# Carrying the score, max and exp pipeline across the batch boundary, with a two-unit Vector lead and re-spaced side pieces

A Trainium2 kernel in raw Bass, reviewed for correctness before it was run.

## The reference

~~~python
import numpy as np
import jax
import jax.numpy as jnp
def _softmax(x, axis=-1):
    return jax.nn.softmax(x, axis=axis)
def _gelu(x):
    return jax.nn.gelu(x, approximate=True)
def _silu(x):
    return jax.nn.silu(x)
def _sigmoid(x):
    return jax.nn.sigmoid(x)
def _layernorm(x, axis=-1, eps=1e-05):
    m = jnp.mean(x, axis=axis, keepdims=True)
    v = jnp.var(x, axis=axis, keepdims=True)
    return (x - m) / jnp.sqrt(v + eps)
def _scatter_add(tgt, idx, src, axis=0):
    return tgt.at[idx].add(src)
def _segment_sum(src, seg, n):
    return jax.ops.segment_sum(src, seg, n)
kernel_name = 'mk_adj_preln_d1_adj_r2_a94aad'
def setup_inputs(seed: int=0):
    np.random.seed(seed)
    _w = jnp.asarray
    def _rec_inputs():
        import jax
        import jax.numpy as jnp
        _gk = jax.random.key(seed)
        x = 7.22e-05 + 1 * jax.random.normal(jax.random.fold_in(_gk, 1), (8, 1024, 512), jnp.float32)
        _a = jax.random.bernoulli(jax.random.fold_in(_gk, 2), 0.015625, (8, 1024, 1024))
        _a = jnp.logical_or(_a, jnp.swapaxes(_a, -1, -2))
        _a = jnp.logical_or(_a, jnp.eye(1024, dtype=bool))
        _af = _a.astype(jnp.float32)
        _af = _af * jax.random.uniform(jax.random.fold_in(_gk, 3), (8, 1024, 1024), jnp.float32, 0.05, 4.42607)
        adj = _af
        return (x, adj)
    x, adj = _rec_inputs()
    def _L0_gnn_setup():
        import jax, jax.numpy as jnp
        import numpy as np
        NUM_HEADS = 16
        key = jax.random.key(seed)
        ks = jax.random.split(key, 7)
        B, N, D = (16, 256, 512)
        return {'x': jax.random.normal(ks[0], (B, N, D), dtype=jnp.float32), 'spatial_encoding': jax.random.normal(ks[1], (B, N, N), dtype=jnp.float32), 'edge_encoding': jax.random.normal(ks[2], (B, N, N), dtype=jnp.float32), 'Wq': jax.random.normal(ks[3], (D, D), dtype=jnp.float32) * D ** (-0.5), 'Wk': jax.random.normal(ks[4], (D, D), dtype=jnp.float32) * D ** (-0.5), 'Wv': jax.random.normal(ks[5], (D, D), dtype=jnp.float32) * D ** (-0.5), 'Wo': jax.random.normal(ks[6], (D, D), dtype=jnp.float32) * D ** (-0.5)}
    _L0_gnn_all = _L0_gnn_setup()
    _L0_gnn_in = {k: v for k, v in _L0_gnn_all.items() if k in ('Wq', 'Wk', 'Wv', 'Wo')}
    del _L0_gnn_all
    return {'x': x, 'adj': adj, 'L0_gnn_Wq': _L0_gnn_in['Wq'], 'L0_gnn_Wk': _L0_gnn_in['Wk'], 'L0_gnn_Wv': _L0_gnn_in['Wv'], 'L0_gnn_Wo': _L0_gnn_in['Wo']}
def reference(x, adj, L0_gnn_Wq, L0_gnn_Wk, L0_gnn_Wv, L0_gnn_Wo):
    import jax
    import jax.numpy as jnp
    def _L0_gnn_ref(x, spatial_encoding, edge_encoding, Wq, Wk, Wv, Wo):
        import jax, jax.numpy as jnp
        import numpy as np
        NUM_HEADS = 16
        B, N, D = x.shape
        H = NUM_HEADS
        hd = D // H
        scale = D ** (-0.5)
        def split_heads(t):
            return t.reshape(B, N, H, hd).transpose(0, 2, 1, 3)
        q = split_heads(x @ Wq.T)
        k = split_heads(x @ Wk.T)
        v = split_heads(x @ Wv.T)
        bias = (spatial_encoding + edge_encoding)[:, None]
        a = jnp.einsum('bhnd,bhmd->bhnm', q, k) * scale + bias
        row_nonzero = jnp.any(a != 0, axis=-1, keepdims=True)
        a = jnp.where(row_nonzero, a, -jnp.inf)
        p = jax.nn.softmax(a, axis=-1)
        p = jnp.where(jnp.isnan(p), 0.0, p)
        o = jnp.einsum('bhnm,bhmd->bhnd', p, v)
        o = o.transpose(0, 2, 1, 3).reshape(B, N, D)
        return o @ Wo.T
    h = jnp.maximum(_layernorm(x, axis=-1), 0.0)
    x = x + _L0_gnn_ref(h, adj, adj, L0_gnn_Wq, L0_gnn_Wk, L0_gnn_Wv, L0_gnn_Wo)
    return x
_drawn_inputs = setup_inputs
def setup_inputs(seed=0):
    import zlib
    import numpy as np
    out = dict(_drawn_inputs(seed))
    spreads = {}
    factors = {'L0_gnn_Wq': 3.331, 'L0_gnn_Wk': 3.282}
    for name, (base, spread) in spreads.items():
        noise = np.random.default_rng([zlib.crc32(name.encode()), seed]).standard_normal(out[name].shape)
        drawn = base * np.exp(spread * noise) if base else spread * noise
        out[name] = jnp.asarray(drawn.astype(out[name].dtype))
    for name, factor in factors.items():
        out[name] = (out[name] * factor).astype(out[name].dtype)
    return out
~~~

## The kernel before

This version passed the check below.

~~~python
from contextlib import ExitStack
import numpy as np
import concourse.bass as bass
from concourse import mybir
ALU = mybir.AluOpType
ACT = mybir.ActivationFunctionType
AX = mybir.AxisListType
F32 = mybir.dt.float32
F32R = mybir.dt.float32r
I32 = mybir.dt.int32
P = 128
B, N, D, HEADS = 8, 1024, 512, 16
HD = D // HEADS
HPG = P // HD
G = HEADS // HPG
NT = N // P
MC = N // P
DC = D // P
HALF = N // 2
UPG = NT * HPG
U = G * UPG
PAIR = 2 * HPG
NP = U // PAIR
LEAF = 64
EPS = 1e-5
NEWTON = 3
RSQRT_BITS = float(0x5F3759DF)
QSCALE = float(D) ** -0.5 / 2.0
HI, LO = 0, 1
PRODUCTS = ((HI, HI), (HI, LO), (LO, HI))
PROJECT = ((2, "k", 0), (5, "k", 1), (18, "q", 0), (21, "q", 1),
           (23, "v", 0), (25, "vt", 0), (27, "v", 1), (29, "vt", 1))
SIDE = [(g * UPG + s, kind, g + 1, i) for g in range(G - 1) for s, kind, i in PROJECT]
LAST = (G - 1) * UPG
SIDE += [(LAST + 2 * t, "ln", G, t) for t in range(NT)]
SIDE += [(LAST + s, kind, G, i) for s, kind, i in (
    (15, "out", 0), (17, "k", 0), (18, "out", 1), (19, "k", 1), (21, "q", 0), (23, "q", 1),
    (25, "out", 2), (26, "out", 3), (30, "out", 4), (31, "out", 5))]
SIDE += [(U, kind, G, i) for kind, i in (
    ("v", 0), ("vt", 0), ("v", 1), ("vt", 1), ("out", 6), ("out", 7))]
SIDE += [(PAIR * (n + 1), "r", 0, n) for n in range(NP)]
SIDE.sort(key=lambda s: (s[0], s[1] != "r"))
FIRST = [(0, "ln", 0, t) for t in range(NT)] + [(0, kind, 0, i) for _, kind, i in PROJECT]
SPLIT = ("k", "q", "ln")
N_SIDE, N_FIRST = len(SIDE), len(FIRST)
N_SPLIT = sum(s[1] in SPLIT for s in SIDE)
N_FIRST_SPLIT = sum(s[1] in SPLIT for s in FIRST)
STACKS = 4 * HPG
def at_slot(slot):
    for n, (at, kind, g, i) in enumerate(SIDE):
        if at == slot:
            yield n, sum(t[1] in SPLIT for t in SIDE[:n]), kind, g, i
def first_pieces():
    for n, (_, kind, g, i) in enumerate(FIRST):
        yield n, sum(t[1] in SPLIT for t in FIRST[:n]), kind, g, i
def number(kind, g, i):
    return next(n for n, s in enumerate(SIDE) if s[1:] == (kind, g, i))
def unit(u):
    g, s = divmod(u, UPG)
    return g, s // HPG, s % HPG
WEIGHTS = ("k", "q", "v")
def weight_load(kind, g):
    return len(WEIGHTS) * g + WEIGHTS.index(kind)
def adj_attention_block(nc, x, adj, wq, wk, wv, wo, y):
    with ExitStack() as ctx:
        def sb(name, shape, dt=F32):
            return ctx.enter_context(nc.sbuf_tensor(name, shape, dt))
        def sem(name):
            return ctx.enter_context(nc.semaphore(name))
        w_split = nc.dram_tensor("w_split", [3, G, P, 2 * DC * P], F32, kind="Internal").ap()
        o_split = nc.dram_tensor("o_split", [2, G, P, N], F32, kind="Internal").ap()
        ident = sb("ident", [P, P])
        hT = [sb("hT_hi", [P, DC, N], F32R), sb("hT_lo", [P, DC, N], F32R)]
        w_proj = sb("w_proj", [P, 2, 2, DC, P], F32R)
        w_out = sb("w_out", [P, 2, DC, D], F32R)
        qf = sb("qf", [P, 2, HALF], F32R)
        kf = sb("kf", [P, 2, HALF], F32R)
        vTh = sb("vTh", [P, HALF])
        q_stack = sb("q_stack", [P, HPG, N], F32R)
        k_stack = sb("k_stack", [P, 2, HPG, N], F32R)
        v_sb = sb("v_sb", [P, 2, MC, P])
        adj_sb = sb("adj_sb", [P, 2, N])
        neg_a = sb("neg_a", [P, 2, N])
        prob = sb("prob", [P, 2, N])
        probT = sb("probT", [P, HPG, MC, 2 * P])
        x_ln = sb("x_ln", [P, 2, D])
        x_res = sb("x_res", [P, 2, D])
        o_norm = sb("o_norm", [P, 2 * P])
        recT = sb("recT", [P, 2 * P])
        o_hl = sb("o_hl", [P, 2, 2 * P], F32R)
        o_in = sb("o_in", [P, 2, 2, G, P], F32R)
        tree = sb("tree", [P, 512 + 256 + 128])
        leaf = sb("leaf", [P, 2, PAIR, LEAF])
        neg_max = sb("neg_max", [P, 2, PAIR])
        neg_sum = sb("neg_sum", [P, PAIR])
        nonzero = sb("nonzero", [P, PAIR])
        rec_sum = sb("rec_sum", [P, PAIR])
        rec = sb("rec", [P, PAIR])
        row_sum = sb("row_sum", [P, 2, PAIR])
        rec_rep = sb("rec_rep", [P, 2, HPG, HD])
        bn = sb("bn", [P, 6])
        mean_var = sb("mean_var", [P, 2])
        var_eps, rstd, newton = sb("var_eps", [P, 1]), sb("rstd", [P, 1]), sb("newton", [P, 1])
        ps = ctx.enter_context(nc.psum_tensor("ps", [P, 8, HALF], F32))
        side = ps[:, 7, :]
        heads_out = ps[:, 6, 0:2 * P]
        s_apart = sem("waits_carried_apart")
        s_zero, s_ident = sem("ident_zeroed"), sem("ident_ready")
        s_wload = [sem(f"weights_loaded_{i}") for i in range(4)]
        s_wt, s_whi, s_wlo = sem("weights_turned"), sem("weights_hi"), sem("weights_lo")
        s_wst = sem("weights_stored")
        s_adj = [sem("adj_loaded_0"), sem("adj_loaded_1")]
        s_x = [sem("x_ln_loaded_0"), sem("x_ln_loaded_1")]
        s_xr = [sem("x_res_loaded_0"), sem("x_res_loaded_1")]
        s_wp = [sem("w_proj_loaded_0"), sem("w_proj_loaded_1")]
        s_oin = [sem("o_in_loaded_0"), sem("o_in_loaded_1")]
        s_kst = sem("k_stacked")
        s_qst = [sem("q_stacked_0"), sem("q_stacked_1")]
        s_qk, s_max, s_exp = sem("scores_ready"), sem("max_ready"), sem("probs_ready")
        s_tree1, s_leaf = sem("scores_read_by_gpsimd"), sem("leaf_ready")
        s_tree = sem("tree_step")
        s_turn = sem("probs_turned")
        s_copy = [sem("first_half_copied"), sem("second_half_copied")]
        s_rr, s_rstep = sem("rec_rep_ready"), sem("rec_step")
        s_pv = sem("heads_ready")
        s_norm, s_ohi, s_olo = sem("o_norm_ready"), sem("o_hi_ready"), sem("o_lo_ready")
        s_ost = sem("o_stored")
        s_piece, s_hi, s_evac = sem("piece_ready"), sem("piece_hi"), sem("piece_evacuated")
        s_bn, s_mv, s_ve, s_guess = sem("bn_ready"), sem("mean_var_ready"), sem("var_eps_ready"), sem("rstd_guessed")
        s_newton, s_xn = sem("newton_step"), sem("xn_ready")
        s_y = [sem("y_stored_0"), sem("y_stored_1")]
        w_dram = (wk, wq, wv, wo)
        w_stage = [hT[0][:].rearrange("p c (h e) -> p (c h) e", h=2), hT[1][:].rearrange("p c (h e) -> p (c h) e", h=2),
                   k_stack[:, 0].rearrange("p c (h e) -> p (c h) e", h=2), w_out[:].rearrange("p s c e -> p (s c) e")]
        w_raw = probT[:].rearrange("p h c n -> p (h c n)").rearrange("p (w o d) -> p w o d", w=4, o=DC)
        block = ctx.enter_context(nc.Block())
        def pieces_before(b):
            return 0 if b is None else N_FIRST + b * N_SIDE
        def splits_before(b):
            return 0 if b is None else N_FIRST_SPLIT + b * N_SPLIT
        def groups_before(b):
            return 0 if b is None else b * G
        def norms_before(b):
            return 0 if b is None else NT + b * NT
        def apart(eng):
            eng.sem_inc(s_apart, 1)
        @block.sync
        def _(sp):
            def load_weights(load):
                g, which = divmod(load, len(WEIGHTS))
                sp.dma_start(w_proj[:, load % 2].rearrange("p s c e -> p (s c e)").bitcast(F32),
                             w_split[which, g % G]).then_inc(s_wp[load % 2], 16)
            def stack(kind, g, half):
                cols = slice(half * HALF, (half + 1) * HALF)
                for h in range(HPG):
                    dims = slice(h * HD, (h + 1) * HD)
                    for r in range(4):
                        rows = slice(r * HD, (r + 1) * HD)
                        if kind == "k":
                            sp.dma_start(k_stack[rows, g % 2, h, cols].bitcast(F32),
                                         kf[dims, r % 2, :].bitcast(F32)).then_inc(s_kst, 16)
                        else:
                            sp.dma_start(q_stack[rows, h, cols].bitcast(F32),
                                         qf[dims, r // 2, :].bitcast(F32)).then_inc(s_qst[half], 16)
            def load_x(b, t):
                sp.dma_start(x_ln[:, t % 2, :], x[b, t * P:(t + 1) * P, :]).then_inc(s_x[t % 2], 16)
            def load_adj(b, t):
                sp.dma_start(adj_sb[:, t % 2, :], adj[b, t * P:(t + 1) * P, :]).then_inc(s_adj[t % 2], 16)
            def store_heads(b, n):
                cols = slice((n % 4) * 2 * P, (n % 4 + 1) * 2 * P)
                sp.wait_ge(s_ohi, b * NP + n + 1)
                apart(sp)
                sp.wait_ge(s_olo, b * NP + n + 1)
                apart(sp)
                sp.dma_start(o_split[:, n // 4, :, cols].rearrange("s p n -> p s n"),
                             o_hl[:].bitcast(F32)).then_inc(s_ost, 16)
            def load_out_inputs(b, t):
                rows = slice(t * P, (t + 1) * P)
                if t >= 2:
                    sp.wait_ge(s_y[t % 2], 16 * (b * (NT // 2) + t // 2))
                    apart(sp)
                sp.dma_start(x_res[:, t % 2, :], x[b, rows, :]).then_inc(s_xr[t % 2], 16)
                sp.wait_ge(s_ost, 16 * (b * NP + (G - 1) * 4 + t // 2 + 1))
                apart(sp)
                for part in (HI, LO):
                    sp.dma_start(o_in[:, t % 2, part].bitcast(F32), o_split[part, :, :, rows].rearrange("g p n -> p g n")
                                 ).then_inc(s_oin[t % 2], 16)
            def after_piece(b, xb, n, kind, g, i):
                done = pieces_before(b) + n + 1
                if kind == "ln" and i + 2 < NT:
                    sp.wait_ge(s_piece, done)
                    apart(sp)
                    load_x(xb, i + 2)
                if kind == "k" or (kind == "q" and (i == 0 or b is None)):
                    if b is not None and kind == "q":
                        sp.wait_ge(s_qk, b * U + (g - 1) * UPG + UPG // 2)
                        apart(sp)
                    sp.wait_ge(s_evac, done)
                    apart(sp)
                    stack(kind, g, i)
                if kind in WEIGHTS and i == 1:
                    sp.wait_ge(s_piece, done)
                    apart(sp)
                    load_weights(weight_load(kind, g) + 2)
                if kind == "out":
                    sp.wait_ge(s_evac, done)
                    apart(sp)
                    sp.dma_start(y[b, i * P:(i + 1) * P, :], x_res[:, i % 2, :]).then_inc(s_y[i % 2], 16)
            for i, w in enumerate(w_dram):
                sp.dma_start(w_raw[:, i], w.rearrange("(o p) d -> p o d", p=P)).then_inc(s_wload[i], 16)
            load_x(0, 0)
            load_x(0, 1)
            load_adj(0, 0)
            for i in range(len(WEIGHTS)):
                sp.wait_ge(s_whi, DC * (i + 1))
                sp.wait_ge(s_wlo, DC * (i + 1))
                for g in range(G):
                    sp.dma_start(w_split[i, g].rearrange("p (s e) -> p s e", e=P),
                                 w_stage[i][:, :, g * P:(g + 1) * P].bitcast(F32)).then_inc(s_wst, 16)
            sp.wait_ge(s_wst, 16 * len(WEIGHTS) * G)
            load_weights(0)
            load_weights(1)
            for n, _, kind, g, i in first_pieces():
                after_piece(None, 0, n, kind, g, i)
            with sp.Fori(0, B) as b:
                nb = (b + 1) % B
                for u in range(U):
                    g, s = divmod(u, UPG)
                    if s % HPG == 0:
                        t = u // HPG + 1
                        if u:
                            sp.wait_ge(s_max, b * U + u)
                            apart(sp)
                        load_adj(b if t < NT * G else nb, t % NT)
                    if u > 0:
                        for n, _, kind, pg, i in at_slot(u - 1):
                            after_piece(b, nb, n, kind, pg, i)
                    if s == UPG - 1:
                        sp.wait_ge(s_qk, b * U + (g + 1) * UPG)
                        apart(sp)
                        sp.wait_ge(s_evac, pieces_before(b) + number("q", g + 1, 1) + 1)
                        apart(sp)
                        stack("q", g + 1, 1)
                    if u >= PAIR + 3 and (u - 3) % PAIR == 0:
                        store_heads(b, (u - 3) // PAIR - 1)
                    if u in (LAST - 4, LAST - 3):
                        load_x(nb, u - LAST + 4)
                    for t, at in ((0, 12), (1, 12), (2, 20), (3, 21), (4, 28), (5, 29)):
                        if u == LAST + at:
                            load_out_inputs(b, t)
                for n, _, kind, pg, i in at_slot(U - 1):
                    after_piece(b, nb, n, kind, pg, i)
                store_heads(b, NP - 1)
                load_out_inputs(b, NT - 2)
                load_out_inputs(b, NT - 1)
                for n, _, kind, pg, i in at_slot(U):
                    after_piece(b, nb, n, kind, pg, i)
                for i in range(2):
                    sp.wait_ge(s_y[i], 16 * (b * (NT // 2) + NT // 2))
                    apart(sp)
            for i in range(2):
                sp.wait_ge(s_y[i], 16 * B * NT // 2)
                apart(sp)
                sp.wait_ge(s_wp[i], 16 * (B * G * len(WEIGHTS) // 2 + (3 if i == 0 else 2)))
                apart(sp)
            sp.wait_ge(s_adj[0], 16 * (B * G * NT // 2 + 1))
            apart(sp)
        @block.gpsimd
        def _(pool):
            def rstd_of(k):
                pool.wait_ge(s_guess, k + 1)
                for step in range(NEWTON):
                    done = (k * NEWTON + step) * 4
                    pool.tensor_tensor(newton[:], rstd[:], rstd[:], ALU.mult).then_inc(s_newton, 1)
                    pool.wait_ge(s_newton, done + 1)
                    pool.tensor_tensor(newton[:], newton[:], var_eps[:], ALU.mult).then_inc(s_newton, 1)
                    pool.wait_ge(s_newton, done + 2)
                    apart(pool)
                    pool.tensor_scalar(newton[:], newton[:], -0.5, 1.5, ALU.mult, ALU.add).then_inc(s_newton, 1)
                    pool.wait_ge(s_newton, done + 3)
                    pool.tensor_tensor(rstd[:], rstd[:], newton[:], ALU.mult).then_inc(s_newton, 1)
                    if step + 1 < NEWTON:
                        pool.wait_ge(s_newton, done + 4)
            pool.memset(ident[:], 0.0).then_inc(s_zero, 1)
            pool.wait_ge(s_zero, 1)
            pool.affine_select(out=ident[:], in_=ident[:], compare_op=ALU.not_equal, fill=1.0, base=0,
                               pattern=[[-1, P]], channel_multiplier=1).then_inc(s_ident, 1)
            for t in range(NT):
                rstd_of(t)
            with pool.Fori(0, B) as b:
                for u in range(U):
                    n = u // PAIR
                    done = b * U + u
                    pool.wait_ge(s_max, done + 1)
                    pool.tensor_tensor(tree[:, 0:512], neg_a[:, u % 2, 0:512], neg_a[:, u % 2, 512:1024],
                                       ALU.add).then_inc(s_tree1, 1)
                    pool.wait_ge(s_tree1, done + 1)
                    pool.tensor_tensor(tree[:, 512:768], tree[:, 0:256], tree[:, 256:512],
                                       ALU.add).then_inc(s_tree, 1)
                    pool.wait_ge(s_tree, done * 2 + 1)
                    pool.tensor_tensor(tree[:, 768:896], tree[:, 512:640], tree[:, 640:768],
                                       ALU.add).then_inc(s_tree, 1)
                    pool.wait_ge(s_tree, done * 2 + 2)
                    pool.tensor_tensor(leaf[:, n % 2, u % PAIR, :], tree[:, 768:832], tree[:, 832:896],
                                       ALU.add).then_inc(s_leaf, 1)
                    if u >= LAST - 1 and (u - LAST) % 2 and (u - LAST + 1) // 2 < NT:
                        rstd_of(norms_before(b) + (u - LAST + 1) // 2)
        @block.tensor
        def _(pe):
            def scores(b, u):
                g, t, h = unit(u)
                if u >= 2:
                    pe.wait_ge(s_max, b * U + u - 1)
                if u % UPG == 0:
                    pe.wait_ge(s_kst, 16 * 2 * STACKS * (b * G + g + 1))
                    pe.wait_ge(s_qst[0], 16 * STACKS * (b * G + g + 1))
                if u % UPG == UPG // 2:
                    pe.wait_ge(s_qst[1], 16 * STACKS * (b * G + g + 1))
                for half in range(2):
                    mm = pe.matmul(ps[:, 2 * (u % 2) + half, :], q_stack[:, h, t * P:(t + 1) * P],
                                   k_stack[:, g % 2, h, half * HALF:(half + 1) * HALF], start=True, stop=True)
                mm.then_inc(s_qk, 1)
            def turn_probs(b, u):
                pe.wait_ge(s_exp, b * U + u + 1)
                for half in range(2):
                    if u:
                        pe.wait_ge(s_copy[half], b * U + u)
                    for c in range(4):
                        mm = pe.transpose(ps[:, 4 + half, c * P:(c + 1) * P],
                                          prob[:, u % 2, (4 * half + c) * P:(4 * half + c + 1) * P], ident[:])
                    mm.then_inc(s_turn, 1)
            def times_v(b, n):
                g = n // 4
                if n:
                    pe.wait_ge(s_norm, b * NP + n)
                pe.wait_ge(s_copy[0], b * U + PAIR * (n + 1))
                pe.wait_ge(s_copy[1], b * U + PAIR * (n + 1))
                pe.wait_ge(s_evac, pieces_before(b) + (number("vt", g, 1) + 1 if g else 0))
                for c in range(MC):
                    for h in range(HPG):
                        mm = pe.matmul(ps[h * HD:(h + 1) * HD, 6, 0:2 * P], v_sb[:, g % 2, c, h * HD:(h + 1) * HD],
                                       probT[:, h, c, :], start=(c == 0), stop=(c == MC - 1))
                mm.then_inc(s_pv, 1)
            def piece(b, n, kind, g, i):
                if n or b is not None:
                    pe.wait_ge(s_evac, pieces_before(b) + n)
                if kind in WEIGHTS:
                    load = weight_load(kind, g)
                    if i == 0:
                        loads = 0 if b is None else b * (G * len(WEIGHTS) // 2)
                        pe.wait_ge(s_wp[load % 2], 16 * (loads + load // 2 + 1))
                    for k, (c, (pw, ph)) in enumerate((c, p) for c in range(DC) for p in PRODUCTS):
                        mm = pe.matmul(side, w_proj[:, load % 2, pw, c, :], hT[ph][:, c, i * HALF:(i + 1) * HALF],
                                       start=(k == 0), stop=(k == DC * len(PRODUCTS) - 1))
                elif kind == "vt":
                    for c in range(4):
                        mm = pe.transpose(side[:, c * P:(c + 1) * P], vTh[:, c * P:(c + 1) * P], ident[:])
                elif kind == "ln":
                    pe.wait_ge(s_xn, norms_before(b) + i + 1)
                    for c in range(DC):
                        mm = pe.transpose(side[:, c * P:(c + 1) * P], x_ln[:, i % 2, c * P:(c + 1) * P], ident[:])
                elif kind == "r":
                    pe.wait_ge(s_rr, b * NP + i + 1)
                    for j in range(2):
                        mm = pe.transpose(side[:, j * P:(j + 1) * P],
                                          rec_rep[:, j].rearrange("p h d -> p (h d)"), ident[:])
                else:
                    pe.wait_ge(s_oin[i % 2], 32 * (b * (NT // 2) + i // 2 + 1))
                    for k, (c, (po, pw)) in enumerate((c, p) for c in range(G) for p in PRODUCTS):
                        mm = pe.matmul(side, o_in[:, i % 2, po, c, :], w_out[:, pw, c, :],
                                       start=(k == 0), stop=(k == G * len(PRODUCTS) - 1))
                mm.then_inc(s_piece, 1)
            pe.wait_ge(s_ident, 1)
            for k in range(4 * DC):
                w, ic = divmod(k, DC)
                if ic == 0:
                    pe.wait_ge(s_wload[w], 16)
                if k >= 4:
                    pe.wait_ge(s_wlo, k - 3)
                for oc in range(DC):
                    mm = pe.transpose(ps[:, k % 4, oc * P:(oc + 1) * P],
                                      w_raw[:, w, oc, ic * P:(ic + 1) * P], ident[:])
                mm.then_inc(s_wt, 1)
            pe.wait_ge(s_wlo, 4 * DC)
            for n, _, kind, g, i in first_pieces():
                piece(None, n, kind, g, i)
            with pe.Fori(0, B) as b:
                scores(b, 0)
                scores(b, 1)
                for u in range(U):
                    if u + 2 < U:
                        scores(b, u + 2)
                    turn_probs(b, u)
                    if u and u % PAIR == 0:
                        times_v(b, u // PAIR - 1)
                    for n, _, kind, g, i in at_slot(u):
                        piece(b, n, kind, g, i)
                times_v(b, NP - 1)
                for n, _, kind, g, i in at_slot(U):
                    piece(b, n, kind, g, i)
        @block.scalar
        def _(act):
            def probs(b, u):
                n = u // PAIR
                act.wait_ge(s_max, b * U + u + 1)
                if u >= 2:
                    act.wait_ge(s_turn, (b * U + u - 1) * 2)
                act.activation(prob[:, u % 2, :], neg_a[:, u % 2, :], ACT.Exp,
                               bias=neg_max[:, n % 2, u % PAIR:u % PAIR + 1], scale=-1.0,
                               accum_out=row_sum[:, n % 2, u % PAIR:u % PAIR + 1]).then_inc(s_exp, 1)
            def copy_turned(b, u):
                _, t, h = unit(u)
                act.wait_ge(s_turn, (b * U + u) * 2 + 1)
                if u >= PAIR:
                    act.wait_ge(s_pv, b * NP + u // PAIR)
                act.copy(probT[:, h, 0:4, (t % 2) * P:(t % 2 + 1) * P],
                         ps[:, 4, :].rearrange("p (c n) -> p c n", n=P)).then_inc(s_copy[0], 1)
            def split_hi(b, n, m, kind, g, i):
                if kind not in SPLIT:
                    return
                act.wait_ge(s_piece, pieces_before(b) + n + 1)
                if kind == "k":
                    if b is not None or i:
                        act.wait_ge(s_kst, 16 * STACKS * (groups_before(b) * 2 + 2 * g + i))
                    act.copy(kf[:, HI, :], side).then_inc(s_hi, 1)
                elif kind == "q":
                    if b is not None or i:
                        act.wait_ge(s_qst[1 - i], 16 * STACKS * (groups_before(b) + g + i))
                    act.mul(qf[:, HI, :], side, QSCALE).then_inc(s_hi, 1)
                else:
                    act.activation(hT[HI][:, :, i * P:(i + 1) * P], side.rearrange("p (c n) -> p c n", n=P),
                                   ACT.Relu).then_inc(s_hi, 1)
            def heads_hi(b, n):
                act.wait_ge(s_norm, b * NP + n + 1)
                if n:
                    act.wait_ge(s_ost, 16 * (b * NP + n))
                act.copy(o_hl[:, HI, :], o_norm[:]).then_inc(s_ohi, 1)
            for k in range(4 * DC):
                w, ic = divmod(k, DC)
                act.wait_ge(s_wt, k + 1)
                act.copy(w_stage[w][:, HI * DC + ic, :], ps[:, k % 4, :]).then_inc(s_whi, 1)
            act.wait_ge(s_wst, 16 * len(WEIGHTS) * G)
            for n, m, kind, g, i in first_pieces():
                split_hi(None, n, m, kind, g, i)
            with act.Fori(0, B) as b:
                probs(b, 0)
                for u in range(U):
                    if u + 1 < U:
                        probs(b, u + 1)
                    if u:
                        for n, m, kind, g, i in at_slot(u - 1):
                            split_hi(b, n, m, kind, g, i)
                    copy_turned(b, u)
                    if u > PAIR and u % PAIR == 1:
                        heads_hi(b, u // PAIR - 1)
                heads_hi(b, NP - 1)
                for n, m, kind, g, i in at_slot(U):
                    split_hi(b, n, m, kind, g, i)
        @block.vector
        def _(dve):
            def bias_and_max(b, u):
                _, t, _ = unit(u)
                n = u // PAIR
                tile = u // HPG
                dve.wait_ge(s_qk, b * U + u + 1)
                if u % HPG == 0:
                    dve.wait_ge(s_adj[tile % 2], 16 * (b * (G * NT // 2) + tile // 2 + 1))
                if u >= 2:
                    dve.wait_ge(s_exp, b * U + u - 1)
                    dve.wait_ge(s_tree1, b * U + u - 1)
                apart(dve)
                dve.tensor_tensor_reduce(
                    neg_a[:, u % 2, :], ps[:, 2 * (u % 2):2 * (u % 2) + 2, :].rearrange("p h m -> p (h m)"),
                    adj_sb[:, tile % 2, :], -2.0, 3.0e38, ALU.add, ALU.min,
                    neg_max[:, n % 2, u % PAIR:u % PAIR + 1]).then_inc(s_max, 1)
            def copy_turned(b, u):
                _, t, h = unit(u)
                dve.wait_ge(s_turn, (b * U + u) * 2 + 2)
                if u >= PAIR:
                    dve.wait_ge(s_pv, b * NP + u // PAIR)
                dve.tensor_copy(probT[:, h, 4:8, (t % 2) * P:(t % 2 + 1) * P],
                                ps[:, 5, :].rearrange("p (c n) -> p c n", n=P)).then_inc(s_copy[1], 1)
            def reciprocals(b, n):
                steps = (b * NP + n) * 5
                dve.wait_ge(s_leaf, b * U + PAIR * (n + 1))
                dve.wait_ge(s_exp, b * U + PAIR * (n + 1))
                dve.tensor_reduce(neg_sum[:], leaf[:, n % 2], AX.X, ALU.add).then_inc(s_rstep, 1)
                dve.reciprocal(rec_sum[:], row_sum[:, n % 2]).then_inc(s_rstep, 1)
                dve.tensor_scalar(nonzero[:], neg_max[:, n % 2], 0.0, None, ALU.not_equal).then_inc(s_rstep, 1)
                dve.wait_ge(s_rstep, steps + 3)
                dve.scalar_tensor_tensor(nonzero[:], neg_sum[:], 0.0, nonzero[:], ALU.not_equal, ALU.max
                                         ).then_inc(s_rstep, 1)
                dve.wait_ge(s_rstep, steps + 4)
                dve.tensor_tensor(rec[:], nonzero[:], rec_sum[:], ALU.mult).then_inc(s_rstep, 1)
                dve.wait_ge(s_rstep, steps + 5)
                dve.tensor_copy(rec_rep[:].rearrange("p j h d -> p (j h) d"),
                                rec[:].unsqueeze(2).to_broadcast([P, PAIR, HD])).then_inc(s_rr, 1)
            def tile_stats(b, t):
                k = norms_before(b) + t
                loads = (t // 2 + 1) if b is None else (b * (NT // 2) + NT // 2 + t // 2 + 1)
                dve.wait_ge(s_x[t % 2], 16 * loads)
                dve.bn_stats(bn[:], x_ln[:, t % 2, :]).then_inc(s_bn, 1)
                dve.wait_ge(s_bn, k + 1)
                apart(dve)
                dve.bn_aggr(mean_var[:], bn[:]).then_inc(s_mv, 1)
                dve.wait_ge(s_mv, k + 1)
                dve.tensor_scalar(var_eps[:], mean_var[:, 1:2], EPS, None, ALU.add).then_inc(s_ve, 1)
                dve.wait_ge(s_ve, k + 1)
                dve.tensor_scalar(rstd[:].bitcast(I32), var_eps[:].bitcast(I32), -0.5, RSQRT_BITS,
                                  ALU.mult, ALU.add).then_inc(s_guess, 1)
            def tile_norm(b, t):
                k = norms_before(b) + t
                dve.wait_ge(s_newton, (k + 1) * NEWTON * 4)
                dve.tensor_scalar(x_ln[:, t % 2, :], x_ln[:, t % 2, :], mean_var[:, 0:1], rstd[:, 0:1],
                                  ALU.subtract, ALU.mult).then_inc(s_xn, 1)
            def evacuate(b, n, m, kind, g, i):
                dve.wait_ge(s_piece, pieces_before(b) + n + 1)
                if kind in SPLIT:
                    dve.wait_ge(s_hi, splits_before(b) + m + 1)
                side_c = side.rearrange("p (c n) -> p c n", n=P)
                if kind == "k":
                    op = dve.scalar_tensor_tensor(kf[:, LO, :], side, 1.0, kf[:, HI, :].bitcast(F32),
                                                  ALU.mult, ALU.subtract)
                elif kind == "q":
                    op = dve.scalar_tensor_tensor(qf[:, LO, :], side, QSCALE, qf[:, HI, :].bitcast(F32),
                                                  ALU.mult, ALU.subtract)
                elif kind == "ln":
                    rows = slice(i * P, (i + 1) * P)
                    op = dve.scalar_tensor_tensor(hT[LO][:, :, rows], side_c, 0.0, hT[HI][:, :, rows].bitcast(F32),
                                                  ALU.max, ALU.subtract)
                elif kind == "v":
                    op = dve.tensor_copy(vTh[:], side)
                elif kind == "vt":
                    op = dve.tensor_copy(v_sb[:, g % 2, 4 * i:4 * i + 4, :], side_c)
                elif kind == "r":
                    op = dve.tensor_copy(recT[:], side[:, 0:2 * P])
                else:
                    dve.wait_ge(s_xr[i % 2], 16 * (b * (NT // 2) + i // 2 + 1))
                    op = dve.tensor_tensor(x_res[:, i % 2, :], side, x_res[:, i % 2, :], ALU.add)
                op.then_inc(s_evac, 1)
                if kind == "r":
                    dve.wait_ge(s_pv, b * NP + i + 1)
                    dve.wait_ge(s_evac, pieces_before(b) + n + 1)
                    dve.tensor_tensor(o_norm[:], heads_out, recT[:], ALU.mult).then_inc(s_norm, 1)
            def heads_lo(b, n):
                dve.wait_ge(s_ohi, b * NP + n + 1)
                dve.tensor_tensor(o_hl[:, LO, :], o_norm[:], o_hl[:, HI, :].bitcast(F32), ALU.subtract
                                  ).then_inc(s_olo, 1)
            for k in range(4 * DC):
                w, ic = divmod(k, DC)
                dve.wait_ge(s_whi, k + 1)
                dve.scalar_tensor_tensor(w_stage[w][:, LO * DC + ic, :], ps[:, k % 4, :], 1.0,
                                         w_stage[w][:, HI * DC + ic, :].bitcast(F32),
                                         ALU.mult, ALU.subtract).then_inc(s_wlo, 1)
            dve.wait_ge(s_wst, 16 * len(WEIGHTS) * G)
            for n, m, kind, g, i in first_pieces():
                if kind == "ln":
                    tile_stats(None, i)
                    tile_norm(None, i)
                evacuate(None, n, m, kind, g, i)
            with dve.Fori(0, B) as b:
                bias_and_max(b, 0)
                for u in range(U):
                    if u + 1 < U:
                        bias_and_max(b, u + 1)
                    if u % PAIR == 2 and u > PAIR:
                        heads_lo(b, u // PAIR - 1)
                    if u:
                        for n, m, kind, g, i in at_slot(u - 1):
                            evacuate(b, n, m, kind, g, i)
                    if u >= LAST and (u - LAST) % 2 == 0 and (u - LAST) // 2 < NT:
                        tile_norm(b, (u - LAST) // 2)
                    copy_turned(b, u)
                    if u and u % PAIR == 0:
                        reciprocals(b, u // PAIR - 1)
                    if u >= LAST - 1 and (u - LAST) % 2 and (u - LAST + 1) // 2 < NT:
                        tile_stats(b, (u - LAST + 1) // 2)
                reciprocals(b, NP - 1)
                for n, m, kind, g, i in at_slot(U - 1):
                    evacuate(b, n, m, kind, g, i)
                for n, m, kind, g, i in at_slot(U):
                    evacuate(b, n, m, kind, g, i)
                    if kind == "r":
                        heads_lo(b, NP - 1)
_INS = ["x", "adj", "L0_gnn_Wq", "L0_gnn_Wk", "L0_gnn_Wv", "L0_gnn_Wo"]
def kernel(**inputs):
    import concourse.bacc as bacc
    from concourse.bass_utils import run_bass_kernel_spmd
    nc = bacc.Bacc("TRN2", target_bir_lowering=False, num_devices=1)
    arrays, args = {}, []
    for name in _INS:
        a = np.ascontiguousarray(inputs[name])
        arrays[f"in_{name}"] = a
        args.append(nc.dram_tensor(f"in_{name}", a.shape, mybir.dt.from_np(a.dtype), kind="ExternalInput").ap())
    out = nc.dram_tensor("out_y", (B, N, D), F32, kind="ExternalOutput").ap()
    adj_attention_block(nc, *args, out)
    r = run_bass_kernel_spmd(nc, [arrays], core_ids=[0])
    return r.results[0]["out_y"]
~~~

## The change

The change keeps the attention pipeline full from one batch to the next. PE, Vector and Scalar start the next batch's first units in the tail of the current one, and Vector now runs its bias-and-max two units ahead instead of one. Side pieces (projections, layer norm, output tiles) are spread so that no unit slot below `U` holds more than one. The layer-norm stages and the output-input loads move to match the new slots.

~~~diff
--- before.py
+++ after.py
@@ -27,20 +27,22 @@
 RSQRT_BITS = float(0x5F3759DF)
 QSCALE = float(D) ** -0.5 / 2.0
 HI, LO = 0, 1
 PRODUCTS = ((HI, HI), (HI, LO), (LO, HI))
-PROJECT = ((2, "k", 0), (5, "k", 1), (18, "q", 0), (21, "q", 1),
+PROJECT = ((1, "k", 0), (6, "k", 1), (15, "q", 0), (20, "q", 1),
            (23, "v", 0), (25, "vt", 0), (27, "v", 1), (29, "vt", 1))
 SIDE = [(g * UPG + s, kind, g + 1, i) for g in range(G - 1) for s, kind, i in PROJECT]
 LAST = (G - 1) * UPG
-SIDE += [(LAST + 2 * t, "ln", G, t) for t in range(NT)]
+SIDE += [(LAST + 2 * t + 1, "ln", G, t) for t in range(NT)]
 SIDE += [(LAST + s, kind, G, i) for s, kind, i in (
-    (15, "out", 0), (17, "k", 0), (18, "out", 1), (19, "k", 1), (21, "q", 0), (23, "q", 1),
-    (25, "out", 2), (26, "out", 3), (30, "out", 4), (31, "out", 5))]
+    (17, "k", 0), (18, "out", 0), (19, "out", 1), (22, "k", 1), (25, "out", 2), (26, "q", 0),
+    (27, "out", 3), (30, "q", 1), (31, "out", 4))]
 SIDE += [(U, kind, G, i) for kind, i in (
-    ("v", 0), ("vt", 0), ("v", 1), ("vt", 1), ("out", 6), ("out", 7))]
+    ("v", 0), ("vt", 0), ("out", 5), ("v", 1), ("vt", 1), ("out", 6), ("out", 7))]
+LEAD = 2
 SIDE += [(PAIR * (n + 1), "r", 0, n) for n in range(NP)]
 SIDE.sort(key=lambda s: (s[0], s[1] != "r"))
+assert all(sum(s[0] == u for s in SIDE) <= 1 for u in range(U))
 FIRST = [(0, "ln", 0, t) for t in range(NT)] + [(0, kind, 0, i) for _, kind, i in PROJECT]
 SPLIT = ("k", "q", "ln")
 N_SIDE, N_FIRST = len(SIDE), len(FIRST)
 N_SPLIT = sum(s[1] in SPLIT for s in SIDE)
@@ -244,18 +246,19 @@
                     if u >= PAIR + 3 and (u - 3) % PAIR == 0:
                         store_heads(b, (u - 3) // PAIR - 1)
                     if u in (LAST - 4, LAST - 3):
                         load_x(nb, u - LAST + 4)
-                    for t, at in ((0, 12), (1, 12), (2, 20), (3, 21), (4, 28), (5, 29)):
+                    for t, at in ((0, 13), (1, 13), (2, 21), (3, 21), (4, 29), (5, 29)):
                         if u == LAST + at:
                             load_out_inputs(b, t)
                 for n, _, kind, pg, i in at_slot(U - 1):
                     after_piece(b, nb, n, kind, pg, i)
                 store_heads(b, NP - 1)
                 load_out_inputs(b, NT - 2)
-                load_out_inputs(b, NT - 1)
                 for n, _, kind, pg, i in at_slot(U):
                     after_piece(b, nb, n, kind, pg, i)
+                    if kind == "out" and i == NT - 3:
+                        load_out_inputs(b, NT - 1)
                 for i in range(2):
                     sp.wait_ge(s_y[i], 16 * (b * (NT // 2) + NT // 2))
                     apart(sp)
             for i in range(2):
@@ -302,10 +305,10 @@
                                        ALU.add).then_inc(s_tree, 1)
                     pool.wait_ge(s_tree, done * 2 + 2)
                     pool.tensor_tensor(leaf[:, n % 2, u % PAIR, :], tree[:, 768:832], tree[:, 832:896],
                                        ALU.add).then_inc(s_leaf, 1)
-                    if u >= LAST - 1 and (u - LAST) % 2 and (u - LAST + 1) // 2 < NT:
-                        rstd_of(norms_before(b) + (u - LAST + 1) // 2)
+                    if u >= LAST and (u - LAST) % 2 == 0 and (u - LAST) // 2 < NT:
+                        rstd_of(norms_before(b) + (u - LAST) // 2)
         @block.tensor
         def _(pe):
             def scores(b, u):
                 g, t, h = unit(u)
@@ -383,14 +386,13 @@
                 mm.then_inc(s_wt, 1)
             pe.wait_ge(s_wlo, 4 * DC)
             for n, _, kind, g, i in first_pieces():
                 piece(None, n, kind, g, i)
+            for u in range(LEAD):
+                scores(0, u)
             with pe.Fori(0, B) as b:
-                scores(b, 0)
-                scores(b, 1)
                 for u in range(U):
-                    if u + 2 < U:
-                        scores(b, u + 2)
+                    scores(b, u + LEAD)
                     turn_probs(b, u)
                     if u and u % PAIR == 0:
                         times_v(b, u // PAIR - 1)
                     for n, _, kind, g, i in at_slot(u):
@@ -441,13 +443,12 @@
                 act.copy(w_stage[w][:, HI * DC + ic, :], ps[:, k % 4, :]).then_inc(s_whi, 1)
             act.wait_ge(s_wst, 16 * len(WEIGHTS) * G)
             for n, m, kind, g, i in first_pieces():
                 split_hi(None, n, m, kind, g, i)
+            probs(0, 0)
             with act.Fori(0, B) as b:
-                probs(b, 0)
                 for u in range(U):
-                    if u + 1 < U:
-                        probs(b, u + 1)
+                    probs(b, u + 1)
                     if u:
                         for n, m, kind, g, i in at_slot(u - 1):
                             split_hi(b, n, m, kind, g, i)
                     copy_turned(b, u)
@@ -557,25 +558,25 @@
                 if kind == "ln":
                     tile_stats(None, i)
                     tile_norm(None, i)
                 evacuate(None, n, m, kind, g, i)
+            for u in range(LEAD):
+                bias_and_max(0, u)
             with dve.Fori(0, B) as b:
-                bias_and_max(b, 0)
                 for u in range(U):
-                    if u + 1 < U:
-                        bias_and_max(b, u + 1)
+                    bias_and_max(b, u + LEAD)
                     if u % PAIR == 2 and u > PAIR:
                         heads_lo(b, u // PAIR - 1)
                     if u:
                         for n, m, kind, g, i in at_slot(u - 1):
                             evacuate(b, n, m, kind, g, i)
-                    if u >= LAST and (u - LAST) % 2 == 0 and (u - LAST) // 2 < NT:
+                    if u > LAST and (u - LAST) % 2 and (u - LAST) // 2 < NT:
                         tile_norm(b, (u - LAST) // 2)
                     copy_turned(b, u)
                     if u and u % PAIR == 0:
                         reciprocals(b, u // PAIR - 1)
-                    if u >= LAST - 1 and (u - LAST) % 2 and (u - LAST + 1) // 2 < NT:
-                        tile_stats(b, (u - LAST + 1) // 2)
+                    if u >= LAST and (u - LAST) % 2 == 0 and (u - LAST) // 2 < NT:
+                        tile_stats(b, (u - LAST) // 2)
                 reciprocals(b, NP - 1)
                 for n, m, kind, g, i in at_slot(U - 1):
                     evacuate(b, n, m, kind, g, i)
                 for n, m, kind, g, i in at_slot(U):
~~~

## The check

The check is the build for the chip, then a run in the instruction-level simulator with its race detector on. The run must end, and the outputs must be finite and agree with the reference within bounds. The ways it can end:

A. it passes
B. a data race: two accesses to the same memory (SBUF, PSUM or DRAM) that nothing orders, a PSUM bank conflict among them
C. a semaphore race: a wait that different increments can meet, or an increment or clear that is not ordered with a wait and can change what the wait sees
D. deadlock or hang: instructions wait on each other for ever, whether the build finds the cycle, the simulator stops, or the run times out
E. NaN or inf turns up in an output or on the way
F. wrong values: finite, but they differ from the reference by more than the check allows
G. a read of memory that was never written or still holds another tile's data, or an access out of bounds
H. the build refuses the kernel: no space, an operand or instruction that the hardware rules do not allow, or a check of the builder such as low-precision accumulation
I. the chip stops the program with an error

## The review, before the run

**Vector's longer lead.** This is the main deadlock risk. In trip `u`, Vector runs `bias_and_max(b, u + LEAD)` before it evacuates slot `u-1`. That call needs `scores(u+2)`, which PE issues only after its slot `u-1` piece. The piece waits for `s_evac >= pieces_before(b) + n`, so every earlier piece must sit in a slot up to `u-2`.
- The new assert demands exactly this. Offsets 1, 6, 15, 20, 23, 25, 27, 29 avoid multiples of 8, where the "r" pieces sit.
- The last group uses 97..111 odd, then 113, 114, 115, 118, 121, 122, 123, 126, 127. Its "r" slots are 96, 104, 112, 120.
- Slot 128 holds several pieces, but no `bias_and_max` interleaves there.

**Units 128 and 129.** `unit(128)` gives g=4, t=0, h=0, so `k_stack[:, 0]` and the first q columns are read.
- `s_kst` is awaited at `16*2*STACKS*(b*G+5)`, which is the next batch's own count.
- k0, k1 and q0 sit at slots 113, 118 and 122. SP stacks them in trips 114, 119 and 123. PE needs them in trip 126, and nothing in trip 123 depends on that.
- q1 at slot 126 is evacuated in trip 127. SP stacks it after `s_qk >= b*U+128`, so columns 512..1023 are no longer read.
- The adjacency tile is 32, slot 0, awaited at `16*(16b+17)`. One initial load plus sixteen per batch reaches it at SP trip 124.
- After the last batch these units read batch 0's data, all of it written. Nothing consumes the result.

**Reused buffers.**
- Scores banks 0–3: `scores(u)` waits `s_max >= b*U+u-1`, which is the read of unit u-2.
- `neg_a`: guarded by `s_exp` and `s_tree1`, both for unit u-2. Units 0 and 1 of later batches now take these waits too.
- `neg_max`, `row_sum`, `leaf`: n=16 uses slot 0. `reciprocals(b,14)` read slot 0 in trip 120, before `bias_and_max(128)` in trip 126. `reciprocals(b,15)` reads slot 1.
- `prob`: `probs(b,128)` waits for turn 126. `probs(b+1,1)` has no `s_turn` wait, but follows `heads_hi(b,15)`. That waits `s_norm`, hence `s_pv`, hence turn 127.
- Banks 4 and 5 at the next `turn_probs(b,0)`: `times_v(b,15)` already waited for all 128 copies.
- `k_stack` and `v_sb`: each overwrite follows a PE piece issued after the last read of that half.

**Layer norm.** `tile_stats(t)` is in Vector trip 96+2t, `rstd_of` follows Pool unit 96+2t, and `tile_norm` and the PE piece are in trip 97+2t.
- `bias_and_max(99+2t)` needs Pool's unit 97+2t, which follows `rstd_of(t)`. The guess for that was issued one Vector trip earlier, so there is no cycle.
- `tile_stats(t+1)` comes after the evacuation of ln t, so `rstd` and `mean_var` are free.
- All eight ln pieces end at slot 111, before k0 at 113.

**Output tiles.**
- Loads 2 and 3 (SP trip 117) follow stores 0 and 1 (trips 115, 116) and `store_heads(13)` (trip 115).
- Loads 4 and 5 (trip 125) follow stores 2 and 3 (trips 122, 124) and `store_heads(14)` (trip 123).
- Out 4 is stored from `at_slot(U-1)`, before load 6.
- Load 7 now follows out 5's store, as its `s_y[1] >= 16*(4b+3)` requires. PE reaches out 7 later.
- At most one store per `s_y` semaphore is in flight. The Trainium skill's DMA page warns that two in flight can fill one count.

**Piece bookkeeping.** The last-group list still has 16 entries. Scalar skips slot 127, which holds "out", not a split kind. The weight-load order k, q, v is preserved; 101 loads match the final 51 and 50.

**Shapes, numerics, build.** Operands, dtypes and arithmetic are unchanged. The pre-loop calls use constant waits.

**Least trusted place:** the batch seam on Scalar, where `probs(b+1,1)` relies on a transitive order. It closes through `s_norm`.

A 90%, B 3%, C 1%, D 3%, E 0.5%, F 1%, G 0.5%, H 0.5%, I 0.5%

Forecast: A

## The result

The version passed the check.

## An earlier try

An earlier version of this change deadlocked:

~~~text
DeadlockException: Deadlock detected!
simulate(): machine quiescent with 7 timeline(s) still parked — deadlock:
  core 0 I-11593: parked on SemWait { wait: SyncWait { sync_type: semaphore, id: 124, ant_name: Some("scores_ready"), wait_mode: sem_ge_reg, wait_value: None, wait_reg: Some("DVE_tmp_11589") }, receive_overhead_ns: 11 }
  core 0 I-12607: parked on DeviceAcquire { device: Engine { engine: Pool, component: WAIT_STAGE }, role: OTHER, parts: DeviceParts { mask: 65535, mode: 0 } }
  core 0 I-12670: parked on SemWait { wait: SyncWait { sync_type: semaphore, id: 142, ant_name: Some("piece_evacuated"), wait_mode: sem_ge_reg, wait_value: None, wait_reg: Some("PE_tmp_6590") }, receive_overhead_ns: 12 }
  core 0 I-2978: parked on SemWait { wait: SyncWait { sync_type: semaphore, id: 146, ant_name: Some("rstd_guessed"), wait_mode: sem_ge_reg, wait_value: None, wait_reg: Some("Pool_tmp_2975") }, receive_overhead_ns: 35 }
  core 0 I-722: parked on SemWait { wait: SyncWait { sync_type: semaphore, id: 140, ant_name: Some("piece_ready"), wait_mode: sem_ge_reg, wait_value: None, wait_reg: Some("SP_tmp_719") }, receive_overhead_ns: 0 }
[cut]
~~~

From that version to this one:

~~~diff
--- before.py
+++ after.py
@@ -32,15 +32,16 @@
            (23, "v", 0), (25, "vt", 0), (27, "v", 1), (29, "vt", 1))
 SIDE = [(g * UPG + s, kind, g + 1, i) for g in range(G - 1) for s, kind, i in PROJECT]
 LAST = (G - 1) * UPG
-SIDE += [(LAST + 2 * t, "ln", G, t) for t in range(NT)]
+SIDE += [(LAST + 2 * t + 1, "ln", G, t) for t in range(NT)]
 SIDE += [(LAST + s, kind, G, i) for s, kind, i in (
-    (16, "k", 0), (17, "out", 0), (19, "out", 1), (21, "k", 1), (24, "q", 0), (25, "out", 2),
-    (27, "out", 3), (29, "q", 1), (31, "out", 4))]
+    (17, "k", 0), (18, "out", 0), (19, "out", 1), (22, "k", 1), (25, "out", 2), (26, "q", 0),
+    (27, "out", 3), (30, "q", 1), (31, "out", 4))]
 SIDE += [(U, kind, G, i) for kind, i in (
     ("v", 0), ("vt", 0), ("out", 5), ("v", 1), ("vt", 1), ("out", 6), ("out", 7))]
 LEAD = 2
 SIDE += [(PAIR * (n + 1), "r", 0, n) for n in range(NP)]
 SIDE.sort(key=lambda s: (s[0], s[1] != "r"))
+assert all(sum(s[0] == u for s in SIDE) <= 1 for u in range(U))
 FIRST = [(0, "ln", 0, t) for t in range(NT)] + [(0, kind, 0, i) for _, kind, i in PROJECT]
 SPLIT = ("k", "q", "ln")
 N_SIDE, N_FIRST = len(SIDE), len(FIRST)
@@ -253,9 +254,10 @@
                     after_piece(b, nb, n, kind, pg, i)
                 store_heads(b, NP - 1)
                 load_out_inputs(b, NT - 2)
-                load_out_inputs(b, NT - 1)
                 for n, _, kind, pg, i in at_slot(U):
                     after_piece(b, nb, n, kind, pg, i)
+                    if kind == "out" and i == NT - 3:
+                        load_out_inputs(b, NT - 1)
                 for i in range(2):
                     sp.wait_ge(s_y[i], 16 * (b * (NT // 2) + NT // 2))
                     apart(sp)
@@ -304,8 +306,8 @@
                     pool.wait_ge(s_tree, done * 2 + 2)
                     pool.tensor_tensor(leaf[:, n % 2, u % PAIR, :], tree[:, 768:832], tree[:, 832:896],
                                        ALU.add).then_inc(s_leaf, 1)
-                    if u >= LAST - 1 and (u - LAST) % 2 and (u - LAST + 1) // 2 < NT:
-                        rstd_of(norms_before(b) + (u - LAST + 1) // 2)
+                    if u >= LAST and (u - LAST) % 2 == 0 and (u - LAST) // 2 < NT:
+                        rstd_of(norms_before(b) + (u - LAST) // 2)
         @block.tensor
         def _(pe):
             def scores(b, u):
@@ -567,13 +569,13 @@
                     if u:
                         for n, m, kind, g, i in at_slot(u - 1):
                             evacuate(b, n, m, kind, g, i)
-                    if u >= LAST and (u - LAST) % 2 == 0 and (u - LAST) // 2 < NT:
+                    if u > LAST and (u - LAST) % 2 and (u - LAST) // 2 < NT:
                         tile_norm(b, (u - LAST) // 2)
                     copy_turned(b, u)
                     if u and u % PAIR == 0:
                         reciprocals(b, u // PAIR - 1)
-                    if u >= LAST - 1 and (u - LAST) % 2 and (u - LAST + 1) // 2 < NT:
-                        tile_stats(b, (u - LAST + 1) // 2)
+                    if u >= LAST and (u - LAST) % 2 == 0 and (u - LAST) // 2 < NT:
+                        tile_stats(b, (u - LAST) // 2)
                 reciprocals(b, NP - 1)
                 for n, m, kind, g, i in at_slot(U - 1):
                     evacuate(b, n, m, kind, g, i)
~~~

## Which parts matter

Each of these was run through the same check:

- the change without its part at lines 31 to 31 (from `PROJECT = ((2, "k", 0), (5, "k", 1), (18, "q", 0), (21, "q", 1),`) of the kernel before: passed the check
- the change without its part at lines 255 to 307 (from `load_out_inputs(b, NT - 1)`) of the kernel before: deadlocked ("DeadlockException: Deadlock detected! / simulate(): machine quiescent with 10 timeline(s) still parked — deadlock: /   core 0 I-11536: parked on SemWait { wait: SyncWait { sync_type: semaphore, id: 127, ant_name: Some("scores_read_by_gpsimd"), wait_mode: sem_ge_reg, wait_value: None, wait_reg: Some("DVE_tmp_11494") }, receive_overhead_ns: 11 }")

## Why

With `U` = 128, `LAST` = 96 and `PAIR` = 8, the riskiest places are the following.

**One side piece per slot, decided by the earlier try.**
- Vector's trip `u` runs `bias_and_max(b, u + LEAD)` and only later evacuates `at_slot(u - 1)`. PE's trip `u` issues `scores(b, u + LEAD)`, after the piece of slot `u - 1` in PE's previous trip. That piece waits on `pe.wait_ge(s_evac, pieces_before(b) + n)`, so every piece before it must be in slot `u - 2` or earlier.
- The earlier try put `"ln"` at `LAST + 2 * t`. Slot 96 then held "r" 11 and "ln" 0.
- In that version's code order, PE's "ln" 0 in trip 96 waits for the evacuation of "r" 11. That evacuation is in Vector's trip 97, behind `bias_and_max(b, 99)`. This call waits for `scores(b, 99)`, which PE issues in trip 97, after "ln" 0.
- The printed waits fit: Vector on `scores_ready`, PE on `piece_evacuated`, Pool on `rstd_guessed`, SP on `piece_ready`. The message does not print the trip, so slot 96 is a count from the code.
- Odd "ln" slots and the moved "k" and "q" remove the shared slots, and the new `assert` refuses them below `U`.
- The `PROJECT` line is not what keeps this safe. With the old offsets 2, 5, 18 and 21, which also avoid multiples of 8, the kernel passed.

**Pool's Newton steps, decided by a run with a part left out.**
- Vector's trip 96+2t runs `bias_and_max(b, 98+2t)` first and `tile_stats(b, t)` near its end. The first waits on `s_tree1` for Pool's unit 96+2t. Pool now finishes that unit before `rstd_of` of tile t, so the guess arrives.
- With lines 255 to 307 put back, Pool enters `rstd_of` for tile 0 after unit 95. It waits there for the guess from Vector's trip 96, while Vector, earlier in that trip, waits for Pool's unit 96. That run deadlocked with Vector parked on `scores_read_by_gpsimd`.

**SP's load of output tile 7.**
- The same left-out part holds the move of `load_out_inputs(b, NT - 1)`. That call waits for `s_y[1] >= 16 * (4b + 3)`, which includes the store of "out" 5. "out" 5 now sits in slot `U`, and SP issues its store from `at_slot(U)`.
- In the old place the load came before that loop, so SP would wait for its own later store. The run does not separate this from the Pool move; restoring only the load was not run.

**The batch seam.**
- `scores(b, 128)` waits for `s_kst` at `b * G + 5` groups and for `s_qst[0]` likewise. SP stacks "k" 0, "k" 1 and "q" 0 in its trips 114, 119 and 123, and PE needs them in trip 126.
- The next batch's columns 512 to 1023 of `q_stack` are stacked after `s_qk` reaches `b * U + 128`, while units 128 and 129 read only columns 0 to 127.
- `bias_and_max` at 128 and 129 keeps the `s_exp` and `s_tree1` waits, because its argument is above 2.
- `probs` of the next batch's unit 1 has no `s_turn` wait. Scalar has already passed `heads_hi(b, NP - 1)`, whose `s_norm` follows `times_v(b, NP - 1)`, which PE issues after the last turn.

The passing run covers the seam as a whole. No run removes one seam wait, so none shows which are needed.

## On a chip

No chip run is shown, so whether the fuller pipeline is faster there is open. The Trainium skill's page "VectorE: DVE Perf Modes" says program order alone does not make a same-engine read-after-write safe. At the seam, Vector reads `neg_max` slot 0 in trip 120 and writes it again in trip 126. The wait `dve.wait_ge(s_rstep, steps + 3)` in `reciprocals` follows that read, so this reuse does not lean on program order alone.

## The review in hindsight

The forecast was right. Two steps decided it: the rule that each earlier piece must lie in slot `u-2` or before, matched to the new `assert`, and the layer-norm count of Vector trips against Pool units. The earlier try broke the first and deadlocked; the run with lines 255 to 307 restored broke the second and deadlocked.

One gap is real. The layer-norm bullet works out `bias_and_max(99+2t)` but passes over `bias_and_max(98+2t)`, which stands ahead of `tile_stats(t)` in the same Vector trip. That call needs Pool's unit 96+2t, which precedes `rstd_of(t)`, so it holds. By the code's order it is the point where the run with lines 255 to 307 restored hung, and the printed `scores_read_by_gpsimd` wait fits. No run tested the Scalar seam, named as least trusted, apart. The bullet on load 7 gave the right reason for its new place.

## What to carry to other kernels

When one engine is moved further ahead of the others, list what it now waits for before each service it still owes, and check that no partner needs that service first. Here a lead of two allowed one side piece per slot below `U`, and an assert on the slot table catches a collision while the kernel is built. Move every stage of a cross-engine chain together: here, by the code's order, moving the stats on Vector one trip without the Newton steps on Pool deadlocks, and the run that put both the old Pool steps and the old load back did deadlock. A load that waits for a store on the same queue must come after that store in the queue's own code.
